# Second-layer weight products moved to a three-term float32r split, with the weight staging, split and folded-weight buffers relocated in SBUF

A Trainium2 kernel in raw Bass, reviewed for correctness before it was run.

## The reference

~~~python
import numpy as np
import jax
import jax.numpy as jnp
def _softmax(x, axis=-1):
    return jax.nn.softmax(x, axis=axis)
def _gelu(x):
    return jax.nn.gelu(x, approximate=True)
def _silu(x):
    return jax.nn.silu(x)
def _sigmoid(x):
    return jax.nn.sigmoid(x)
def _layernorm(x, axis=-1, eps=1e-05):
    m = jnp.mean(x, axis=axis, keepdims=True)
    v = jnp.var(x, axis=axis, keepdims=True)
    return (x - m) / jnp.sqrt(v + eps)
def _scatter_add(tgt, idx, src, axis=0):
    return tgt.at[idx].add(src)
def _segment_sum(src, seg, n):
    return jax.ops.segment_sum(src, seg, n)
kernel_name = 'mk_rec_standalone_d1_rec_r8_721921'
def setup_inputs(seed: int=0):
    np.random.seed(seed)
    _w = jnp.asarray
    def _rec_inputs():
        import jax
        import jax.numpy as jnp
        _rk = jax.random.key(seed)
        r_inputs = -0.000886322 + 1.00077 * jax.random.normal(jax.random.fold_in(_rk, 1), (512, 26, 32), jnp.float32)
        return r_inputs
    r_inputs = _rec_inputs()
    def _L0_rec_setup():
        import jax, jax.numpy as jnp
        import numpy as np
        M_FIELDS = 26
        H1 = 128
        H2 = 128
        BATCH = 256
        EMB_K = 32
        def _cin_layer(x_prev, x0, W, b):
            return jnp.einsum('bik,bjk,hij->bhk', x_prev, x0, W) + b[None, :, None]
        key = jax.random.key(seed)
        k0, k1, k2, k3, k4 = jax.random.split(key, 5)
        inputs = jax.random.normal(k0, (BATCH, M_FIELDS, EMB_K), dtype=jnp.float32)
        W1 = jax.random.normal(k1, (H1, M_FIELDS, M_FIELDS), dtype=jnp.float32) * 0.05
        b1 = jax.random.normal(k2, (H1,), dtype=jnp.float32) * 0.05
        W2 = jax.random.normal(k3, (H2, H1, M_FIELDS), dtype=jnp.float32) * 0.05
        b2 = jax.random.normal(k4, (H2,), dtype=jnp.float32) * 0.05
        return {'inputs': inputs, 'W1': W1, 'b1': b1, 'W2': W2, 'b2': b2}
    _L0_rec_all = _L0_rec_setup()
    _L0_rec_in = {k: v for k, v in _L0_rec_all.items() if k in ('W1', 'b1', 'W2', 'b2')}
    del _L0_rec_all
    return {'r_inputs': r_inputs, 'L0_rec_W1': _L0_rec_in['W1'], 'L0_rec_b1': _L0_rec_in['b1'], 'L0_rec_W2': _L0_rec_in['W2'], 'L0_rec_b2': _L0_rec_in['b2']}
def reference(r_inputs, L0_rec_W1, L0_rec_b1, L0_rec_W2, L0_rec_b2):
    import jax
    import jax.numpy as jnp
    def _L0_rec_ref(inputs, W1, b1, W2, b2):
        import jax, jax.numpy as jnp
        import numpy as np
        M_FIELDS = 26
        H1 = 128
        H2 = 128
        BATCH = 256
        EMB_K = 32
        def _cin_layer(x_prev, x0, W, b):
            return jnp.einsum('bik,bjk,hij->bhk', x_prev, x0, W) + b[None, :, None]
        x1 = _cin_layer(inputs, inputs, W1, b1)
        x2 = _cin_layer(x1, inputs, W2, b2)
        res = jnp.concatenate([x1, x2], axis=1)
        return jnp.sum(res, axis=-1)
    y = _L0_rec_ref(r_inputs, L0_rec_W1, L0_rec_b1, L0_rec_W2, L0_rec_b2)
    return y
_drawn_inputs = setup_inputs
def setup_inputs(seed=0):
    import zlib
    import numpy as np
    out = dict(_drawn_inputs(seed))
    spreads = {}
    factors = {}
    for name, (base, spread) in spreads.items():
        noise = np.random.default_rng([zlib.crc32(name.encode()), seed]).standard_normal(out[name].shape)
        drawn = base * np.exp(spread * noise) if base else spread * noise
        out[name] = jnp.asarray(drawn.astype(out[name].dtype))
    for name, factor in factors.items():
        out[name] = (out[name] * factor).astype(out[name].dtype)
    return out
~~~

## The kernel before

This version passed the check below.

~~~python
from contextlib import ExitStack
import numpy as np
import concourse.bass as bass
from concourse import mybir
F32 = mybir.dt.float32
ACT = mybir.ActivationFunctionType
ALU = mybir.AluOpType
BATCH, M, K = 512, 26, 32
H = 128
MC = M + 1
BL = 128 // K
GROUPS = BATCH // BL
GB = 16
BLOCKS = GROUPS // GB
HALF = M // 2
def tri(n):
    return n * (n + 1) // 2
def tet(n):
    return n * (n + 1) * (n + 2) // 6
FIELD_PAIRS = tri(HALF)
SIZES = [FIELD_PAIRS, FIELD_PAIRS + 1 + HALF]
CC = FIELD_PAIRS
COLS = [0, SIZES[0]]
PAIRS = sum(SIZES)
CROSS = HALF * HALF
W_SIZES = [FIELD_PAIRS, FIELD_PAIRS + 1]
W_COLS = [0, FIELD_PAIRS + CROSS]
WEIGHTS = sum(W_SIZES) + CROSS
INNER = tet(HALF)
SPARE = 128 - FIELD_PAIRS
HIGH_TILES = -(-INNER // 128)
HIGH_ROWS = -(-INNER // HIGH_TILES)
INNER_CUTS = [list(range(0, INNER, rows)) + [INNER] for rows in (SPARE, HIGH_ROWS)]
LOW_ROWS = [FIELD_PAIRS + r1 - r0 for r0, r1 in zip(INNER_CUTS[0], INNER_CUTS[0][1:])]
def common_pieces(starts, cuts):
    return [(max(a0, b0), min(a1, b1), i, t)
            for i, (a0, a1) in enumerate(zip(starts, starts[1:]))
            for t, (b0, b1) in enumerate(zip(cuts, cuts[1:])) if max(a0, b0) < min(a1, b1)]
INNER_MOVES = [common_pieces([tet(k) for k in range(HALF + 1)], cuts) for cuts in INNER_CUTS]
SECOND_ROW = [SIZES[0], SIZES[1], 0]
SECOND_CUTS = [0, 128 - SIZES[0], 256 - PAIRS, CROSS]
SECOND_MOVES = common_pieces([HALF * a for a in range(HALF + 1)], SECOND_CUTS)
SECOND_ROWS = [128, 128, CROSS - SECOND_CUTS[2]]
assert len(LOW_ROWS) == HALF and SECOND_ROWS[2] <= 128
BANK = 512
BANKS = 8
WIDTH = BL * MC
PER_BANK = BANK // WIDTH
FILLS = 2 * GB // PER_BANK
C_PER_BANK = BANK // H
SLOTS = [HALF, HALF + 1]
LOW_FILLS = [(s, min(s + C_PER_BANK, HALF)) for s in range(0, HALF, C_PER_BANK)]
C_FILLS = LOW_FILLS + [(HALF, HALF + 1)]
D_FILL = FILLS
BLOCK1_FILL = D_FILL + M
C_FILL = BLOCK1_FILL + FILLS
REST_FILL = C_FILL + len(C_FILLS) - 2 * FILLS
SUM_BANKS = [REST_FILL % BANKS, (REST_FILL + 1) % BANKS]
EVACUATED_D = D_FILL + 2 * M
BLOCK1_EVACUATED = BLOCK1_FILL + M
C_EVACUATED = C_FILL + M
REST_EVACUATED = REST_FILL + M
INNER_FILL = REST_FILL + FILLS * BLOCKS + 2
LOW_TURN = 6
assert GB % PER_BANK == 0 and FILLS % BANKS == 0 and max(SIZES) <= 128 and HIGH_TILES <= C_PER_BANK
INNER_EVACUATED = REST_EVACUATED + FILLS * BLOCKS
HIGH_EVACUATED = INNER_EVACUATED - FILLS // 2
def build(nc, x_cols, w_pairs, w1_t, w2_t, b2, eye, factors, out_t):
    with ExitStack() as ctx:
        def sb(name, shape):
            return ctx.enter_context(nc.sbuf_tensor(name, shape, F32))
        def sem(name):
            return ctx.enter_context(nc.semaphore(name))
        x_dense = sb("x_dense", [128, GROUPS, MC])
        x_diag = sb("x_diag", [128, 2, BL, GB, MC])
        slot0 = sb("slot0", [128, GB * PAIRS])
        slot1 = sb("slot1", [128, GB * PAIRS])
        prods = [s[:, :].rearrange("p (g n) -> p g n", n=PAIRS) for s in (slot0, slot1)]
        moments = sb("moments", [128, 2 * MC, BATCH])
        w_sum = sb("w_sum", [128, WEIGHTS])
        u_t = sb("u_t", [128, 3, H])
        w2s = sb("w2s", [128, M, H])
        ident = sb("ident", [128, H])
        b2_raw = sb("b2_raw", [128, 1])
        b2_k = sb("b2_k", [128, 1])
        warm = sb("warm", [128, 1])
        factor = sb("factor", [128, HALF + 1 + HIGH_TILES])
        coef = sb("coef", [128, sum(SLOTS) + HIGH_TILES, H])
        d_own = [sb(f"d_own{n}", [128, HALF, W_SIZES[n]]) for n in range(2)]
        ps = ctx.enter_context(nc.psum_tensor("ps", [128, BANKS, BANK], F32))
        raw = coef[:, :, :].rearrange("p s h -> p (s h)")
        NW, NU = 2 * WEIGHTS, 2 * 3 * H
        w_raw = raw[:, 0:NW].rearrange("p (a n) -> p a n", a=2)
        u_t_raw = raw[:, NW:NW + NU].rearrange("p (a n h) -> p a n h", a=2, h=H)
        late = BATCH // 2
        d_cross = moments[:, 0:M, late:late + CROSS].rearrange("p j (a b) -> p j a b", b=HALF)
        d_other = [moments[:, M + HALF * (1 - n):M + HALF * (2 - n),
                           late + SIZES[1]:late + SIZES[1] + W_SIZES[n]]
                   for n in range(2)]
        high_sum = moments[:, M + HALF:M + HALF + SLOTS[1], late:late + SIZES[1]]
        w2_flat = w2s[:, :, :].rearrange("p j h -> p (j h)")
        low_sum = w2_flat[:, 0:HALF * 128].rearrange("p (s r) -> p s r", r=128)
        second = w2_flat[:, HALF * 128:HALF * 128 + BATCH]
        NG = HIGH_TILES * BATCH
        x_flat = x_dense[:, :, :].rearrange("p g m -> p (g m)")
        gathered = x_flat[:, 0:NG].rearrange("p (t b) -> p t b", b=BATCH)
        inner_sum = [x_flat[:, NG + n * INNER:NG + (n + 1) * INNER] for n in range(2)]
        res = slot0[:, 0:2 * BATCH].rearrange("p (a b) -> p a b", a=2)
        w_loaded = sem("w_loaded")
        w2_loaded = sem("w2_loaded")
        small_loaded = sem("small_loaded")
        x_first = sem("x_first")
        x_second = sem("x_second")
        x_rest = sem("x_rest")
        diag_zeroed = sem("diag_zeroed")
        diag_copied = sem("diag_copied")
        diag_loaded = [sem("diag_loaded0"), sem("diag_loaded1")]
        w_summed = sem("w_summed")
        constant_zeroed = sem("constant_zeroed")
        cross_part = sem("cross_part")
        own_kept = sem("own_kept")
        inner_part = sem("inner_part")
        inner_ready = sem("inner_ready")
        low_ready = sem("low_ready")
        gathered_low = [sem(f"gathered_low{m}") for m in range(len(LOW_FILLS))]
        gathered_high = sem("gathered_high")
        ones_set = sem("ones_set")
        high_summed = sem("high_summed")
        low_summed = sem("low_summed")
        high_prods0 = sem("high_prods0")
        low_prods0 = sem("low_prods0")
        prods_ready = sem("prods_ready")
        weights_filled = sem("weights_filled")
        filled = sem("filled")
        evacuated = sem("evacuated")
        cross_ready = sem("cross_ready")
        first_sum = sem("first_sum")
        second_sum = sem("second_sum")
        b2_ready = sem("b2_ready")
        res_ready = sem("res_ready")
        stored = sem("stored")
        def bank(n):
            return ps[:, n % BANKS, :]
        def half_products(eng, t, slot, n, g0=0, g1=GB):
            x = x_dense[:, bass.ds(t * GB + g0, g1 - g0), :]
            lo = n * HALF
            out = prods[slot][:, g0:g1, COLS[n]:COLS[n] + SIZES[n]]
            for b in range(HALF):
                last = eng.tensor_tensor(
                    out[:, :, tri(b):tri(b + 1)], x[:, :, lo:lo + b + 1],
                    x[:, :, lo + b:lo + b + 1].to_broadcast([128, g1 - g0, b + 1]), ALU.mult)
            if n:
                last = eng.tensor_tensor(
                    out[:, :, CC + 1:], x[:, :, HALF:M],
                    x[:, :, M:MC].to_broadcast([128, g1 - g0, HALF]), ALU.mult)
            return last
        block = ctx.enter_context(nc.Block())
        @block.sync
        def _(sp):
            def load_diag(t, slot):
                for bl in range(BL):
                    rows = slice(K * bl, K * (bl + 1))
                    sp.dma_start(x_diag[rows, slot, bl].rearrange("p g m -> p (g m)"),
                                 x_cols[rows, bass.ds(t * (GB * MC), GB * MC)]).then_inc(diag_loaded[slot], 16)
            sp.dma_start(x_flat[:, 0:GB * MC], x_cols[:, 0:GB * MC]).then_inc(x_first, 16)
            sp.dma_start(raw[:, 0:NW], w_pairs).then_inc(w_loaded, 16)
            sp.dma_start(x_flat[:, GB * MC:2 * GB * MC], x_cols[:, GB * MC:2 * GB * MC]).then_inc(x_second, 16)
            sp.dma_start(w2_flat, w2_t).then_inc(w2_loaded, 16)
            sp.dma_start(raw[:, NW:NW + NU], w1_t).then_inc(small_loaded, 16)
            sp.dma_start(ident[:, :], eye).then_inc(small_loaded, 16)
            sp.dma_start(b2_raw[:, :], b2).then_inc(small_loaded, 16)
            sp.dma_start(factor[:, :], factors).then_inc(small_loaded, 16)
            sp.wait_ge(diag_zeroed, 2)
            load_diag(1, 1)
            sp.dma_start(x_flat[:, 2 * GB * MC:], x_cols[:, 2 * GB * MC:]).then_inc(x_rest, 16)
            with sp.Fori(1, BLOCKS // 2) as i:
                for slot in range(2):
                    sp.wait_ge(filled, i * (2 * FILLS) + (slot - 1) * FILLS)
                    load_diag(2 * i + slot, slot)
            def gather_high(moves):
                for r0, r1, k, t in moves:
                    row = r0 - INNER_CUTS[1][t]
                    sp.dma_start(gathered[row:row + r1 - r0, t, :],
                                 moments[r0 - tet(k):r1 - tet(k), MC + HALF + k, :]).then_inc(gathered_high, 16)
            sp.wait_ge(prods_ready, 2 * (BLOCKS - 1))
            sp.wait_ge(evacuated, HIGH_EVACUATED)
            gather_high([move for move in INNER_MOVES[1] if move[3] == 0])
            sp.wait_ge(evacuated, INNER_EVACUATED)
            for r0, r1, k, t in INNER_MOVES[0]:
                row = FIELD_PAIRS + r0 - INNER_CUTS[0][t]
                sp.dma_start(moments[row:row + r1 - r0, HALF + t, :], moments[r0 - tet(k):r1 - tet(k), k, :]
                             ).then_inc(gathered_low[t // C_PER_BANK], 16)
            gather_high([move for move in INNER_MOVES[1] if move[3] > 0])
            for n in range(2):
                sp.wait_ge(res_ready, n + 1)
                sp.dma_start(out_t[n], res[:, n, :]).then_inc(stored, 16)
            sp.wait_ge(stored, 32)
        @block.gpsimd
        def _(pool):
            nc.gpsimd.memset(x_diag[:, 0], 0.0).then_inc(diag_zeroed, 1)
            pool.wait_ge(x_first, 16)
            half_products(nc.gpsimd, 0, 0, 0).then_inc(low_prods0, 1)
            nc.gpsimd.memset(x_diag[:, 1], 0.0).then_inc(diag_zeroed, 1)
            nc.gpsimd.memset(high_sum[:, 0:HALF, CC:CC + 1], 0.0).then_inc(constant_zeroed, 1)
            nc.gpsimd.memset(high_sum[:, HALF, 0:CC + 1], 0.0).then_inc(constant_zeroed, 1)
            pool.wait_ge(evacuated, HIGH_EVACUATED)
            places = (moments[:, M, :], moments[:, MC + M, :], second)
            for r0, r1, a, t in SECOND_MOVES:
                row = SECOND_ROW[t] + r0 - SECOND_CUTS[t]
                b = CC + 1 + r0 - HALF * a
                pool.dma_start(places[t][row:row + r1 - r0, :],
                               moments[b:b + r1 - r0, MC + a, :]).then_inc(cross_ready, 16)
        @block.vector
        def _(dve):
            for p in prods:
                nc.vector.memset(p[:, :, COLS[1] + CC:COLS[1] + CC + 1], 1.0).then_inc(ones_set, 1)
            dve.wait_ge(x_first, 16)
            half_products(nc.vector, 0, 0, 1, 0, GB // 2).then_inc(high_prods0, 1)
            half_products(nc.vector, 0, 0, 1, GB // 2, GB).then_inc(high_prods0, 1)
            dve.wait_ge(w_loaded, 16)
            nc.vector.tensor_tensor(w_sum[:, :], w_raw[:, 0, :], w_raw[:, 1, :], ALU.add).then_inc(w_summed, 1)
            dve.wait_ge(x_second, 16)
            for n in (1, 0):
                half_products(nc.vector, 1, 1, n).then_inc(prods_ready, 1)
            dve.wait_ge(small_loaded, 64)
            nc.vector.tensor_tensor(u_t[:, :, :], u_t_raw[:, 0], u_t_raw[:, 1], ALU.add).then_inc(w_summed, 1)
            nc.vector.tensor_scalar(b2_k[:, :], b2_raw[:, :], float(K), None, ALU.mult).then_inc(b2_ready, 1)
            for j in range(M):
                n = j // HALF
                dve.wait_ge(evacuated, D_FILL + 2 * (j + 1))
                nc.vector.tensor_copy(
                    d_own[n][:, j % HALF, :],
                    bank(D_FILL + j)[:, W_COLS[n]:W_COLS[n] + W_SIZES[n]]).then_inc(own_kept, 1)
                if n:
                    c = j - HALF
                    nc.vector.tensor_tensor(low_sum[:, :, tri(c):tri(c + 1)],
                                            d_cross[:, c, 0:c + 1, :].rearrange("p a b -> p b a"),
                                            d_cross[:, 0:c + 1, c, :].rearrange("p a b -> p b a"), ALU.add)
                    last = nc.vector.tensor_tensor(high_sum[:, 0:HALF, tri(c):tri(c + 1)],
                                                   d_cross[:, HALF + c, :, 0:c + 1],
                                                   d_cross[:, HALF:HALF + c + 1, :, c].rearrange("p b a -> p a b"),
                                                   ALU.add)
            last.then_inc(cross_part, 1)
            dve.wait_ge(cross_part, 1)
            dve.wait_ge(constant_zeroed, 2)
            dve.wait_ge(own_kept, M)
            nc.vector.tensor_copy(high_sum[:, HALF, CC + 1:], d_own[1][:, :, CC]).then_inc(high_summed, 1)
            for n, sums, summed in ((1, high_sum, high_summed), (0, low_sum, low_summed)):
                part = sums[:, 0:HALF, 0:W_SIZES[n]]
                nc.vector.tensor_tensor(part, part, d_other[n], ALU.add).then_inc(summed, 1)
            dve.wait_ge(x_rest, 16)
            with dve.Fori(1, BLOCKS // 2) as i:
                for slot in range(2):
                    t = 2 * i + slot
                    for f, n in enumerate((1, 0)):
                        dve.wait_ge(filled, t * FILLS + ((f + 1) * (FILLS // 2) - 2 * FILLS))
                        half_products(nc.vector, t, slot, n).then_inc(prods_ready, 1)
            dve.wait_ge(prods_ready, 2 * (BLOCKS - 1))
            for n in range(2):
                d = d_own[n]
                for k in range(HALF):
                    for j in range(k + 1):
                        at = tet(k) + tri(j)
                        last = nc.vector.tensor_tensor(inner_sum[n][:, at:at + j + 1],
                                                       d[:, j, tri(k):tri(k) + j + 1],
                                                       d[:, 0:j + 1, tri(k) + j], ALU.add)
                last.then_inc(inner_part, 1)
                dve.wait_ge(inner_part, n + 1)
                for k in range(HALF):
                    part = inner_sum[n][:, tet(k):tet(k + 1)]
                    last = nc.vector.tensor_tensor(part, part, d[:, k, 0:tri(k + 1)], ALU.add)
                last.then_inc(inner_ready, 1)
                if n == 0:
                    dve.wait_ge(inner_ready, 1)
                    dve.wait_ge(low_summed, 1)
                    whole = INNER // SPARE
                    nc.vector.tensor_copy(low_sum[:, 0:whole, FIELD_PAIRS:],
                                          inner_sum[0][:, 0:whole * SPARE].rearrange("p (s r) -> p s r", r=SPARE))
                    nc.vector.tensor_copy(low_sum[:, whole, FIELD_PAIRS:LOW_ROWS[whole]],
                                          inner_sum[0][:, whole * SPARE:]).then_inc(low_ready, 1)
        @block.tensor
        def _(pe):
            def fill_banks(slot, fills, first_bank, left=None, before=None):
                for f in fills:
                    n = 1 - f // (FILLS // 2)
                    if left is not None:
                        pe.wait_ge(left, before + (f + 1 - BANKS))
                    for g in range(PER_BANK):
                        gg = f % (FILLS // 2) * PER_BANK + g
                        last = nc.tensor.matmul(
                            bank(first_bank + f)[0:SIZES[n], g * WIDTH:(g + 1) * WIDTH],
                            prods[slot][:, gg, COLS[n]:COLS[n] + SIZES[n]],
                            x_diag[:, slot, :, gg, :], start=True, stop=True)
                    last.then_inc(filled, 1)
            def block_moments(slot, first_bank, left, before, ready, diag_count):
                pe.wait_ge(diag_loaded[slot], diag_count)
                for n in range(2):
                    pe.wait_ge(prods_ready, ready + n)
                    fill_banks(slot, range(n * (FILLS // 2), (n + 1) * (FILLS // 2)), first_bank, left, before)
            pe.wait_ge(ones_set, 2)
            pe.wait_ge(diag_copied, BL)
            for part in range(2):
                pe.wait_ge(high_prods0, part + 1)
                fill_banks(0, range(part * (FILLS // 4), (part + 1) * (FILLS // 4)), 0)
            pe.wait_ge(low_prods0, 1)
            fill_banks(0, range(FILLS // 2, FILLS), 0)
            pe.wait_ge(w_summed, 1)
            pe.wait_ge(w2_loaded, 16)
            for j in range(M):
                n = D_FILL + j
                if j >= BANKS:
                    pe.wait_ge(own_kept, j - BANKS + 1)
                else:
                    pe.wait_ge(evacuated, n - BANKS + 1)
                nc.tensor.matmul(bank(n)[:, 0:WEIGHTS], w2s[:, j, :], w_sum[:, :],
                                 start=True, stop=True).then_inc(weights_filled, 1)
            block_moments(1, BLOCK1_FILL, own_kept, M, 1, 16 * BL)
            def turn(fill, pieces):
                for i, piece in enumerate(pieces):
                    last = nc.tensor.transpose(bank(fill)[0:piece.shape[1], i * H:(i + 1) * H], piece,
                                               ident[:, :])
                last.then_inc(weights_filled, 1)
            pe.wait_ge(small_loaded, 64)
            pe.wait_ge(high_summed, 2)
            for m, (s0, s1) in enumerate(C_FILLS):
                pe.wait_ge(evacuated, C_EVACUATED + m - BANKS + 1)
                turn(C_FILL + m, [high_sum[:, s, 0:W_SIZES[1] if s < HALF else SIZES[1]] for s in range(s0, s1)])
            with pe.Fori(1, BLOCKS // 2) as i:
                for slot in range(2):
                    block_moments(slot, REST_FILL, evacuated, i * (2 * FILLS) + (REST_EVACUATED + FILLS * slot),
                                  i * 4 + (2 * slot - 1), (i + slot) * (16 * BL))
            def add(rows, slot, values, first=False, last=False):
                return nc.tensor.matmul(ps[:, SUM_BANKS[1], :], coef[0:rows, slot, :], values[0:rows, :],
                                        start=first, stop=last)
            pe.wait_ge(evacuated, HIGH_EVACUATED)
            for s in range(SLOTS[1]):
                if s == LOW_TURN:
                    pe.wait_ge(evacuated, INNER_EVACUATED)
                    pe.wait_ge(low_ready, 1)
                    for m, (s0, s1) in enumerate(LOW_FILLS):
                        turn(INNER_FILL + m, [low_sum[:, l, 0:LOW_ROWS[l]] for l in range(s0, s1)])
                rows, third = (W_SIZES[1], s) if s < HALF else (SIZES[1], M)
                add(rows, HALF + s, moments[:, MC + third, :], first=s == 0)
            for m, (s0, s1) in enumerate(LOW_FILLS):
                pe.wait_ge(gathered_low[m], 16 * sum(t // C_PER_BANK == m for _, _, _, t in INNER_MOVES[0]))
                for s in range(s0, s1):
                    pe.wait_ge(evacuated, INNER_EVACUATED + s + 1)
                    add(LOW_ROWS[s], s, moments[:, HALF + s, :])
                if m == 0:
                    pe.wait_ge(w_summed, 2)
                    pe.wait_ge(cross_ready, 16 * len(SECOND_MOVES))
                    for t, values in enumerate((moments[:, M, :], moments[:, MC + M, :], second)):
                        last = nc.tensor.matmul(ps[:, SUM_BANKS[0], :], u_t[0:SECOND_ROWS[t], t, :],
                                                values[0:SECOND_ROWS[t], :], start=t == 0, stop=t == 2)
                    last.then_inc(first_sum, 1)
                if m == 1:
                    pe.wait_ge(inner_ready, 2)
                    turn(INNER_FILL + len(LOW_FILLS),
                         [inner_sum[1][:, r0:r1] for r0, r1 in zip(INNER_CUTS[1], INNER_CUTS[1][1:])])
            pe.wait_ge(evacuated, INNER_EVACUATED + HALF + HIGH_TILES)
            pe.wait_ge(gathered_high, 16 * len(INNER_MOVES[1]))
            for t in range(HIGH_TILES):
                last = add(INNER_CUTS[1][t + 1] - INNER_CUTS[1][t], sum(SLOTS) + t, gathered[:, t, :],
                           last=t == HIGH_TILES - 1)
            last.then_inc(second_sum, 1)
        @block.scalar
        def _(act):
            act.wait_ge(ones_set, 2)
            nc.scalar.activation(warm[:, :], prods[1][:, 0, COLS[1] + CC:COLS[1] + CC + 1], ACT.Copy)
            act.wait_ge(diag_zeroed, 1)
            act.wait_ge(x_first, 16)
            for bl in range(BL):
                rows = slice(K * bl, K * (bl + 1))
                nc.scalar.activation(x_diag[rows, 0, bl], x_dense[rows, 0:GB, :], ACT.Copy
                                     ).then_inc(diag_copied, 1)
            def keep_moments(t, first_bank):
                nb = PER_BANK * BL
                f = 0
                for n in (1, 0):
                    for q in range(GB // PER_BANK):
                        act.wait_ge(filled, t * FILLS + (f + 1))
                        nc.scalar.activation(
                            moments[0:SIZES[n], MC * n:MC * (n + 1), bass.ds(t * (GB * BL) + q * nb, nb)],
                            bank(first_bank + f)[0:SIZES[n], 0:PER_BANK * WIDTH].rearrange(
                                "p (b m) -> p m b", m=MC), ACT.Copy).then_inc(evacuated, 1)
                        f += 1
            keep_moments(0, 0)
            for j in range(M):
                act.wait_ge(weights_filled, j + 1)
                n = 1 - j // HALF
                nc.scalar.activation(moments[:, j, late:late + CROSS],
                                     bank(D_FILL + j)[:, FIELD_PAIRS:FIELD_PAIRS + CROSS],
                                     ACT.Copy).then_inc(evacuated, 1)
                nc.scalar.activation(d_other[n][:, j % HALF, :],
                                     bank(D_FILL + j)[:, W_COLS[n]:W_COLS[n] + W_SIZES[n]],
                                     ACT.Copy).then_inc(evacuated, 1)
            keep_moments(1, BLOCK1_FILL)
            act.wait_ge(small_loaded, 64)
            act.wait_ge(w_summed, 2)
            for m, (s0, s1) in enumerate(C_FILLS):
                act.wait_ge(weights_filled, M + m + 1)
                rows = W_SIZES[1] if s0 < HALF else SIZES[1]
                nc.scalar.activation(
                    coef[0:rows, HALF + s0:HALF + s1, :].rearrange("p s h -> p (s h)"),
                    bank(C_FILL + m)[0:rows, 0:(s1 - s0) * H], ACT.Copy,
                    scale=factor[0:rows, HALF:HALF + 1]).then_inc(evacuated, 1)
            with act.Fori(1, BLOCKS // 2) as i:
                for slot in range(2):
                    keep_moments(2 * i + slot, REST_FILL)
            def keep_turned(fill, rows, place, slot, column):
                nc.scalar.activation(coef[0:rows, slot, :], bank(fill)[0:rows, place * H:(place + 1) * H],
                                     ACT.Copy, scale=factor[0:rows, column:column + 1]).then_inc(evacuated, 1)
            for m, (s0, s1) in enumerate(LOW_FILLS):
                act.wait_ge(weights_filled, M + len(C_FILLS) + m + 1)
                for s in range(s0, s1):
                    keep_turned(INNER_FILL + m, LOW_ROWS[s], s - s0, s, s)
            act.wait_ge(weights_filled, M + len(C_FILLS) + len(LOW_FILLS) + 1)
            for t in range(HIGH_TILES):
                keep_turned(INNER_FILL + len(LOW_FILLS), INNER_CUTS[1][t + 1] - INNER_CUTS[1][t], t,
                            sum(SLOTS) + t, HALF + 1 + t)
            act.wait_ge(first_sum, 1)
            nc.scalar.activation(res[:, 0, :], ps[:, SUM_BANKS[0], :], ACT.Copy).then_inc(res_ready, 1)
            act.wait_ge(b2_ready, 1)
            act.wait_ge(second_sum, 1)
            nc.scalar.activation(res[:, 1, :], ps[:, SUM_BANKS[1], :], ACT.Identity,
                                 bias=b2_k[:, 0:1]).then_inc(res_ready, 1)
def kernel(r_inputs, L0_rec_W1, L0_rec_b1, L0_rec_W2, L0_rec_b2):
    import concourse.bacc as bacc
    from concourse.bass_utils import run_bass_kernel_spmd
    x, w1, b1, w2, b2 = (np.asarray(a) for a in (r_inputs, L0_rec_W1, L0_rec_b1, L0_rec_W2, L0_rec_b2))
    x_cols = np.ones((BL, K, GROUPS, MC), np.float32)
    x_cols[..., :M] = x.reshape(GROUPS, BL, M, K).transpose(1, 3, 0, 2)
    pairs = np.zeros((2, H, WEIGHTS), np.float32)
    for n, lo in enumerate((0, HALF)):
        for b in range(HALF):
            at = W_COLS[n] + tri(b)
            pairs[0, :, at:at + b + 1] = w1[:, lo:lo + b + 1, lo + b]
            pairs[1, :, at:at + b + 1] = w1[:, lo + b, lo:lo + b + 1]
    pairs[0, :, W_COLS[1] + CC] = b1
    cross = pairs[:, :, FIELD_PAIRS:FIELD_PAIRS + CROSS]
    cross[0] = w1[:, :HALF, HALF:].reshape(H, CROSS)
    cross[1] = w1[:, HALF:, :HALF].transpose(0, 2, 1).reshape(H, CROSS)
    w1_t = np.zeros((128, 2, 3, H), np.float32)
    for n in range(2):
        w1_t[:W_SIZES[n], :, n, :] = pairs[:, :, W_COLS[n]:W_COLS[n] + W_SIZES[n]].transpose(2, 0, 1)
        for b in range(HALF):
            w1_t[tri(b) + b, 1, n, :] = 0.0
    for t in range(3):
        part = cross[:, :, SECOND_CUTS[t]:SECOND_CUTS[t + 1]].transpose(2, 0, 1)
        w1_t[SECOND_ROW[t]:SECOND_ROW[t] + len(part), :, t, :] = part
    factors = np.ones((128, HALF + 1 + HIGH_TILES), np.float32)
    for b in range(HALF):
        factors[tri(b) + b, :HALF + 1] = 1 / 2
    times = np.array([(1, 2, 6)[3 - len({i, j, k})] for k in range(HALF) for j in range(k + 1)
                      for i in range(j + 1)], np.float32)
    for n, (row, column) in enumerate(((FIELD_PAIRS, 0), (0, HALF + 1))):
        for t, (r0, r1) in enumerate(zip(INNER_CUTS[n], INNER_CUTS[n][1:])):
            factors[row:row + r1 - r0, column + t] = 1 / times[r0:r1]
    arrays = {
        "x_cols": x_cols.reshape(128, GROUPS * MC),
        "w_pairs": pairs.transpose(1, 0, 2).reshape(H, -1),
        "w1_t": w1_t.reshape(128, -1),
        "w2_t": w2.transpose(1, 2, 0).reshape(H, M * H),
        "b2": b2.reshape(H, 1),
        "eye": np.eye(H, dtype=np.float32),
        "factors": factors,
    }
    arrays = {name: np.ascontiguousarray(a) for name, a in arrays.items()}
    nc = bacc.Bacc("TRN2", target_bir_lowering=False, num_devices=1)
    args = [nc.dram_tensor(name, a.shape, F32, kind="ExternalInput").ap() for name, a in arrays.items()]
    out = nc.dram_tensor("out_t", (2, H, BATCH), F32, kind="ExternalOutput").ap()
    build(nc, *args, out)
    got = run_bass_kernel_spmd(nc, [arrays], core_ids=[0]).results[0]["out_t"]
    return np.ascontiguousarray(got.transpose(2, 0, 1).reshape(BATCH, 2 * H))
~~~

## The change

The products of `w2` with the paired first-layer weights ran as full fp32 matmuls. This version splits both operands into a rounded float32r part and a float32r remainder, then accumulates hi·hi + hi·lo + lo·hi in one PSUM group per field. ScalarE rounds `w2` in seven parts between the block 0 evacuations, GpSimd forms the remainders, and VectorE splits the paired weights. To make room, raw weights land in columns of `moments` that are not needed until block 2. `low_sum` and `coef` take over the space of the split `w2`, and `second` moves into slot 0 of `x_diag`.

~~~diff
--- before.py
+++ after.py
@@ -2,8 +2,9 @@
 import numpy as np
 import concourse.bass as bass
 from concourse import mybir
 F32 = mybir.dt.float32
+F32R = mybir.dt.float32r
 ACT = mybir.ActivationFunctionType
 ALU = mybir.AluOpType
 BATCH, M, K = 512, 26, 32
 H = 128
@@ -25,8 +26,12 @@
 CROSS = HALF * HALF
 W_SIZES = [FIELD_PAIRS, FIELD_PAIRS + 1]
 W_COLS = [0, FIELD_PAIRS + CROSS]
 WEIGHTS = sum(W_SIZES) + CROSS
+W_ROWS = -(-WEIGHTS // 128)
+PART = 4
+W2_LOADS = [(0, M // PART // 2 * PART), (M // PART // 2 * PART, M)]
+W2_PARTS = [(j, min(j + PART, M)) for j in range(0, M, PART)]
 INNER = tet(HALF)
 SPARE = 128 - FIELD_PAIRS
 HIGH_TILES = -(-INNER // 128)
 HIGH_ROWS = -(-INNER // HIGH_TILES)
@@ -61,62 +66,70 @@
 C_EVACUATED = C_FILL + M
 REST_EVACUATED = REST_FILL + M
 INNER_FILL = REST_FILL + FILLS * BLOCKS + 2
 LOW_TURN = 6
+assert len(W2_PARTS) < FILLS
 assert GB % PER_BANK == 0 and FILLS % BANKS == 0 and max(SIZES) <= 128 and HIGH_TILES <= C_PER_BANK
 INNER_EVACUATED = REST_EVACUATED + FILLS * BLOCKS
 HIGH_EVACUATED = INNER_EVACUATED - FILLS // 2
 def build(nc, x_cols, w_pairs, w1_t, w2_t, b2, eye, factors, out_t):
     with ExitStack() as ctx:
-        def sb(name, shape):
-            return ctx.enter_context(nc.sbuf_tensor(name, shape, F32))
+        def sb(name, shape, dtype=F32):
+            return ctx.enter_context(nc.sbuf_tensor(name, shape, dtype))
         def sem(name):
             return ctx.enter_context(nc.semaphore(name))
         x_dense = sb("x_dense", [128, GROUPS, MC])
         x_diag = sb("x_diag", [128, 2, BL, GB, MC])
         slot0 = sb("slot0", [128, GB * PAIRS])
         slot1 = sb("slot1", [128, GB * PAIRS])
         prods = [s[:, :].rearrange("p (g n) -> p g n", n=PAIRS) for s in (slot0, slot1)]
         moments = sb("moments", [128, 2 * MC, BATCH])
-        w_sum = sb("w_sum", [128, WEIGHTS])
+        w_hi = sb("w_hi", [128, W_ROWS, 128], F32R)
+        w_lo = sb("w_lo", [128, W_ROWS, 128], F32R)
         u_t = sb("u_t", [128, 3, H])
-        w2s = sb("w2s", [128, M, H])
         ident = sb("ident", [128, H])
         b2_raw = sb("b2_raw", [128, 1])
         b2_k = sb("b2_k", [128, 1])
         warm = sb("warm", [128, 1])
         factor = sb("factor", [128, HALF + 1 + HIGH_TILES])
+        d_own = [sb(f"d_own{n}", [128, HALF, W_SIZES[n]]) for n in range(2)]
+        with (nc.sbuf_tensor("w2_hi", [128, M, H], F32R) as w2_hi,
+              nc.sbuf_tensor("w2_lo", [128, M, H], F32R) as w2_lo):
+            pass
+        low_sum = sb("low_sum", [128, HALF, 128])
         coef = sb("coef", [128, sum(SLOTS) + HIGH_TILES, H])
-        d_own = [sb(f"d_own{n}", [128, HALF, W_SIZES[n]]) for n in range(2)]
         ps = ctx.enter_context(nc.psum_tensor("ps", [128, BANKS, BANK], F32))
-        raw = coef[:, :, :].rearrange("p s h -> p (s h)")
-        NW, NU = 2 * WEIGHTS, 2 * 3 * H
-        w_raw = raw[:, 0:NW].rearrange("p (a n) -> p a n", a=2)
-        u_t_raw = raw[:, NW:NW + NU].rearrange("p (a n h) -> p a n h", a=2, h=H)
+        early = 2 * GB * BL
+        raw = moments[:, :, early:early + H]
+        w2_raw = raw[:, 0:M, :]
+        w_raw = raw[:, M:M + 2 * W_ROWS, :]
+        w_sum = w_raw[:, 0:W_ROWS, :]
+        u_t_raw = raw[:, M + 2 * W_ROWS:M + 2 * W_ROWS + 6, :]
         late = BATCH // 2
         d_cross = moments[:, 0:M, late:late + CROSS].rearrange("p j (a b) -> p j a b", b=HALF)
         d_other = [moments[:, M + HALF * (1 - n):M + HALF * (2 - n),
                            late + SIZES[1]:late + SIZES[1] + W_SIZES[n]]
                    for n in range(2)]
         high_sum = moments[:, M + HALF:M + HALF + SLOTS[1], late:late + SIZES[1]]
-        w2_flat = w2s[:, :, :].rearrange("p j h -> p (j h)")
-        low_sum = w2_flat[:, 0:HALF * 128].rearrange("p (s r) -> p s r", r=128)
-        second = w2_flat[:, HALF * 128:HALF * 128 + BATCH]
+        second = x_diag[:, 0].rearrange("p a g m -> p (a g m)")[:, 0:BATCH]
         NG = HIGH_TILES * BATCH
         x_flat = x_dense[:, :, :].rearrange("p g m -> p (g m)")
         gathered = x_flat[:, 0:NG].rearrange("p (t b) -> p t b", b=BATCH)
         inner_sum = [x_flat[:, NG + n * INNER:NG + (n + 1) * INNER] for n in range(2)]
         res = slot0[:, 0:2 * BATCH].rearrange("p (a b) -> p a b", a=2)
         w_loaded = sem("w_loaded")
-        w2_loaded = sem("w2_loaded")
+        w2_loaded = [sem("w2_loaded0"), sem("w2_loaded1")]
+        w2_hi_ready = sem("w2_hi_ready")
+        w2_lo_ready = sem("w2_lo_ready")
         small_loaded = sem("small_loaded")
         x_first = sem("x_first")
         x_second = sem("x_second")
         x_rest = sem("x_rest")
         diag_zeroed = sem("diag_zeroed")
         diag_copied = sem("diag_copied")
         diag_loaded = [sem("diag_loaded0"), sem("diag_loaded1")]
-        w_summed = sem("w_summed")
+        w_split = sem("w_split")
+        u_ready = sem("u_ready")
         constant_zeroed = sem("constant_zeroed")
         cross_part = sem("cross_part")
         own_kept = sem("own_kept")
         inner_part = sem("inner_part")
@@ -162,12 +175,14 @@
                     rows = slice(K * bl, K * (bl + 1))
                     sp.dma_start(x_diag[rows, slot, bl].rearrange("p g m -> p (g m)"),
                                  x_cols[rows, bass.ds(t * (GB * MC), GB * MC)]).then_inc(diag_loaded[slot], 16)
             sp.dma_start(x_flat[:, 0:GB * MC], x_cols[:, 0:GB * MC]).then_inc(x_first, 16)
-            sp.dma_start(raw[:, 0:NW], w_pairs).then_inc(w_loaded, 16)
+            sp.dma_start(w_raw, w_pairs.rearrange("p (r c) -> p r c", c=128)).then_inc(w_loaded, 16)
             sp.dma_start(x_flat[:, GB * MC:2 * GB * MC], x_cols[:, GB * MC:2 * GB * MC]).then_inc(x_second, 16)
-            sp.dma_start(w2_flat, w2_t).then_inc(w2_loaded, 16)
-            sp.dma_start(raw[:, NW:NW + NU], w1_t).then_inc(small_loaded, 16)
+            for part, (j0, j1) in enumerate(W2_LOADS):
+                sp.dma_start(w2_raw[:, j0:j1, :], w2_t[:, j0 * H:j1 * H].rearrange("p (r c) -> p r c", c=H)
+                             ).then_inc(w2_loaded[part], 16)
+            sp.dma_start(u_t_raw, w1_t.rearrange("p (r c) -> p r c", c=H)).then_inc(small_loaded, 16)
             sp.dma_start(ident[:, :], eye).then_inc(small_loaded, 16)
             sp.dma_start(b2_raw[:, :], b2).then_inc(small_loaded, 16)
             sp.dma_start(factor[:, :], factors).then_inc(small_loaded, 16)
             sp.wait_ge(diag_zeroed, 2)
@@ -199,8 +214,12 @@
         def _(pool):
             nc.gpsimd.memset(x_diag[:, 0], 0.0).then_inc(diag_zeroed, 1)
             pool.wait_ge(x_first, 16)
             half_products(nc.gpsimd, 0, 0, 0).then_inc(low_prods0, 1)
+            for m, (j0, j1) in enumerate(W2_PARTS):
+                pool.wait_ge(w2_hi_ready, m + 1)
+                nc.gpsimd.tensor_tensor(w2_lo[:, j0:j1, :], w2_raw[:, j0:j1, :], w2_hi[:, j0:j1, :].bitcast(F32),
+                                        ALU.subtract).then_inc(w2_lo_ready, 1)
             nc.gpsimd.memset(x_diag[:, 1], 0.0).then_inc(diag_zeroed, 1)
             nc.gpsimd.memset(high_sum[:, 0:HALF, CC:CC + 1], 0.0).then_inc(constant_zeroed, 1)
             nc.gpsimd.memset(high_sum[:, HALF, 0:CC + 1], 0.0).then_inc(constant_zeroed, 1)
             pool.wait_ge(evacuated, HIGH_EVACUATED)
@@ -217,14 +236,19 @@
             dve.wait_ge(x_first, 16)
             half_products(nc.vector, 0, 0, 1, 0, GB // 2).then_inc(high_prods0, 1)
             half_products(nc.vector, 0, 0, 1, GB // 2, GB).then_inc(high_prods0, 1)
             dve.wait_ge(w_loaded, 16)
-            nc.vector.tensor_tensor(w_sum[:, :], w_raw[:, 0, :], w_raw[:, 1, :], ALU.add).then_inc(w_summed, 1)
+            nc.vector.tensor_tensor(w_sum, w_sum, w_raw[:, W_ROWS:, :], ALU.add).then_inc(w_split, 1)
+            dve.wait_ge(w_split, 1)
+            nc.vector.tensor_copy(w_hi[:, :, :], w_sum).then_inc(w_split, 1)
+            dve.wait_ge(w_split, 2)
+            nc.vector.tensor_tensor(w_lo[:, :, :], w_sum, w_hi[:, :, :].bitcast(F32), ALU.subtract
+                                    ).then_inc(w_split, 1)
             dve.wait_ge(x_second, 16)
             for n in (1, 0):
                 half_products(nc.vector, 1, 1, n).then_inc(prods_ready, 1)
             dve.wait_ge(small_loaded, 64)
-            nc.vector.tensor_tensor(u_t[:, :, :], u_t_raw[:, 0], u_t_raw[:, 1], ALU.add).then_inc(w_summed, 1)
+            nc.vector.tensor_tensor(u_t[:, :, :], u_t_raw[:, 0:3, :], u_t_raw[:, 3:6, :], ALU.add).then_inc(u_ready, 1)
             nc.vector.tensor_scalar(b2_k[:, :], b2_raw[:, :], float(K), None, ALU.mult).then_inc(b2_ready, 1)
             for j in range(M):
                 n = j // HALF
                 dve.wait_ge(evacuated, D_FILL + 2 * (j + 1))
@@ -303,18 +327,22 @@
                 pe.wait_ge(high_prods0, part + 1)
                 fill_banks(0, range(part * (FILLS // 4), (part + 1) * (FILLS // 4)), 0)
             pe.wait_ge(low_prods0, 1)
             fill_banks(0, range(FILLS // 2, FILLS), 0)
-            pe.wait_ge(w_summed, 1)
-            pe.wait_ge(w2_loaded, 16)
+            pe.wait_ge(w_split, 3)
             for j in range(M):
                 n = D_FILL + j
+                if j % PART == 0:
+                    pe.wait_ge(w2_lo_ready, j // PART + 1)
                 if j >= BANKS:
                     pe.wait_ge(own_kept, j - BANKS + 1)
                 else:
                     pe.wait_ge(evacuated, n - BANKS + 1)
-                nc.tensor.matmul(bank(n)[:, 0:WEIGHTS], w2s[:, j, :], w_sum[:, :],
-                                 start=True, stop=True).then_inc(weights_filled, 1)
+                out = bank(n)[:, 0:WEIGHTS]
+                hi, lo = (w[:, :, :].rearrange("p r c -> p (r c)")[:, 0:WEIGHTS] for w in (w_hi, w_lo))
+                nc.tensor.matmul(out, w2_hi[:, j, :], hi, start=True, stop=False)
+                nc.tensor.matmul(out, w2_hi[:, j, :], lo, start=False, stop=False)
+                nc.tensor.matmul(out, w2_lo[:, j, :], hi, start=False, stop=True).then_inc(weights_filled, 1)
             block_moments(1, BLOCK1_FILL, own_kept, M, 1, 16 * BL)
             def turn(fill, pieces):
                 for i, piece in enumerate(pieces):
                     last = nc.tensor.transpose(bank(fill)[0:piece.shape[1], i * H:(i + 1) * H], piece,
@@ -346,9 +374,9 @@
                 for s in range(s0, s1):
                     pe.wait_ge(evacuated, INNER_EVACUATED + s + 1)
                     add(LOW_ROWS[s], s, moments[:, HALF + s, :])
                 if m == 0:
-                    pe.wait_ge(w_summed, 2)
+                    pe.wait_ge(u_ready, 1)
                     pe.wait_ge(cross_ready, 16 * len(SECOND_MOVES))
                     for t, values in enumerate((moments[:, M, :], moments[:, MC + M, :], second)):
                         last = nc.tensor.matmul(ps[:, SUM_BANKS[0], :], u_t[0:SECOND_ROWS[t], t, :],
                                                 values[0:SECOND_ROWS[t], :], start=t == 0, stop=t == 2)
@@ -372,20 +400,23 @@
             for bl in range(BL):
                 rows = slice(K * bl, K * (bl + 1))
                 nc.scalar.activation(x_diag[rows, 0, bl], x_dense[rows, 0:GB, :], ACT.Copy
                                      ).then_inc(diag_copied, 1)
-            def keep_moments(t, first_bank):
+            def keep_bank(t, f, first_bank):
                 nb = PER_BANK * BL
-                f = 0
-                for n in (1, 0):
-                    for q in range(GB // PER_BANK):
-                        act.wait_ge(filled, t * FILLS + (f + 1))
-                        nc.scalar.activation(
-                            moments[0:SIZES[n], MC * n:MC * (n + 1), bass.ds(t * (GB * BL) + q * nb, nb)],
-                            bank(first_bank + f)[0:SIZES[n], 0:PER_BANK * WIDTH].rearrange(
-                                "p (b m) -> p m b", m=MC), ACT.Copy).then_inc(evacuated, 1)
-                        f += 1
-            keep_moments(0, 0)
+                n, q = 1 - f // (FILLS // 2), f % (FILLS // 2)
+                act.wait_ge(filled, t * FILLS + (f + 1))
+                nc.scalar.activation(
+                    moments[0:SIZES[n], MC * n:MC * (n + 1), bass.ds(t * (GB * BL) + q * nb, nb)],
+                    bank(first_bank + f)[0:SIZES[n], 0:PER_BANK * WIDTH].rearrange("p (b m) -> p m b", m=MC),
+                    ACT.Copy).then_inc(evacuated, 1)
+            for f in range(FILLS):
+                keep_bank(0, f, 0)
+                if f and f <= len(W2_PARTS):
+                    j0, j1 = W2_PARTS[f - 1]
+                    act.wait_ge(w2_loaded[j1 > W2_LOADS[0][1]], 16)
+                    nc.scalar.activation(w2_hi[:, j0:j1, :], w2_raw[:, j0:j1, :], ACT.Copy
+                                         ).then_inc(w2_hi_ready, 1)
             for j in range(M):
                 act.wait_ge(weights_filled, j + 1)
                 n = 1 - j // HALF
                 nc.scalar.activation(moments[:, j, late:late + CROSS],
@@ -393,11 +424,11 @@
                                      ACT.Copy).then_inc(evacuated, 1)
                 nc.scalar.activation(d_other[n][:, j % HALF, :],
                                      bank(D_FILL + j)[:, W_COLS[n]:W_COLS[n] + W_SIZES[n]],
                                      ACT.Copy).then_inc(evacuated, 1)
-            keep_moments(1, BLOCK1_FILL)
+            for f in range(FILLS):
+                keep_bank(1, f, BLOCK1_FILL)
             act.wait_ge(small_loaded, 64)
-            act.wait_ge(w_summed, 2)
             for m, (s0, s1) in enumerate(C_FILLS):
                 act.wait_ge(weights_filled, M + m + 1)
                 rows = W_SIZES[1] if s0 < HALF else SIZES[1]
                 nc.scalar.activation(
@@ -405,9 +436,10 @@
                     bank(C_FILL + m)[0:rows, 0:(s1 - s0) * H], ACT.Copy,
                     scale=factor[0:rows, HALF:HALF + 1]).then_inc(evacuated, 1)
             with act.Fori(1, BLOCKS // 2) as i:
                 for slot in range(2):
-                    keep_moments(2 * i + slot, REST_FILL)
+                    for f in range(FILLS):
+                        keep_bank(2 * i + slot, f, REST_FILL)
             def keep_turned(fill, rows, place, slot, column):
                 nc.scalar.activation(coef[0:rows, slot, :], bank(fill)[0:rows, place * H:(place + 1) * H],
                                      ACT.Copy, scale=factor[0:rows, column:column + 1]).then_inc(evacuated, 1)
             for m, (s0, s1) in enumerate(LOW_FILLS):
@@ -429,9 +461,9 @@
     from concourse.bass_utils import run_bass_kernel_spmd
     x, w1, b1, w2, b2 = (np.asarray(a) for a in (r_inputs, L0_rec_W1, L0_rec_b1, L0_rec_W2, L0_rec_b2))
     x_cols = np.ones((BL, K, GROUPS, MC), np.float32)
     x_cols[..., :M] = x.reshape(GROUPS, BL, M, K).transpose(1, 3, 0, 2)
-    pairs = np.zeros((2, H, WEIGHTS), np.float32)
+    pairs = np.zeros((2, H, W_ROWS * 128), np.float32)
     for n, lo in enumerate((0, HALF)):
         for b in range(HALF):
             at = W_COLS[n] + tri(b)
             pairs[0, :, at:at + b + 1] = w1[:, lo:lo + b + 1, lo + b]
~~~

## The check

The check is the build for the chip, then a run in the instruction-level simulator with its race detector on. The run must end, and the outputs must be finite and agree with the reference within bounds. The ways it can end:

A. it passes
B. a data race: two accesses to the same memory (SBUF, PSUM or DRAM) that nothing orders, a PSUM bank conflict among them
C. a semaphore race: a wait that different increments can meet, or an increment or clear that is not ordered with a wait and can change what the wait sees
D. deadlock or hang: instructions wait on each other for ever, whether the build finds the cycle, the simulator stops, or the run times out
E. NaN or inf turns up in an output or on the way
F. wrong values: finite, but they differ from the reference by more than the check allows
G. a read of memory that was never written or still holds another tile's data, or an access out of bounds
H. the build refuses the kernel: no space, an operand or instruction that the hardware rules do not allow, or a check of the builder such as low-precision accumulation
I. the chip stops the program with an error

## The review, before the run

Constants: WEIGHTS = 352, W_ROWS = 3, FILLS = 8, W2_LOADS = (0,12),(12,26). There are seven W2_PARTS. INNER_EVACUATED = 121 and HIGH_EVACUATED = 117.

**Space.** The peak comes before the `with` that holds `w2_hi` and `w2_lo` closes: about 204.7 KB per partition against about 212,800 usable bytes. The old layout needed about 205.6 KB. After release, `low_sum` (6,656 B) and `coef` (15,872 B) fit within the 26,624 B released.

**`low_sum` over `w2_hi`.** This place deserves the least trust.
- With ascending allocation, `low_sum` covers exactly `w2_hi[:, 0:13, :]`.
- DVE first writes it at j = 13, after `evacuated` reaches 8 + 28 = 36. That means ACT saw `weights_filled` at 14, so all matmuls up to j = 13 have read their operands.
- GpSimd reads of those rows end before PE passes `w2_lo_ready` ≥ 4 at j = 12.

**`coef` over the rest of `w2_hi` and part of `w2_lo`.** ACT first writes it after `weights_filled` ≥ 27, when every D matmul is complete. Dropping the ACT wait on `w_summed` is sound because raw weights no longer sit in `coef`.

**Raw weights in `moments[:, :, 128:256]`.**
- Blocks 0 and 1 write columns 0–127. `d_cross`, `d_other` and `high_sum` start at 256 or later.
- Block 2 is the first to overwrite the staging columns.
- The ACT reads are ordered before it through `w2_hi_ready`, GpSimd, `w2_lo_ready`, PE and `weights_filled`. GpSimd reads reach ACT through `w2_lo_ready` 7, PE and `weights_filled`.
- `w_sum` reads reach it through `w_split` 3. The `u_t_raw` read precedes `high_summed` on DVE, which PE awaits before the C transposes that ACT awaits.
- The later gather DMAs into these rows come later still.

**`second` in `x_diag[:, 0]`.** The last reader of slot 0 is block 6. GpSimd issues its DMAs after `evacuated` ≥ 117, halfway through block 7, which uses slot 1. The last slot 0 load was consumed before that. The matmul reads only rows 0–108, all written by the moves.

**Split chain.**
- ACT waits on the right load: `j1 > 12` selects the second semaphore, and no part straddles 12.
- GpSimd waits `w2_hi_ready` m + 1, which also orders it after the load.
- PE waits `w2_lo_ready` j//4 + 1, at most 7, which equals the increments given.
- DVE waits on its own `w_split` before each dependent step. Each new compute semaphore has one incrementing engine, and each `w2_loaded` has one DMA.

**Deadlock.** The second diagonal memset now follows the seven subtracts, so SP's `diag_zeroed` 2 waits for all `w2` parts. Those need ACT to reach f = 7, hence PE fills 0–7. Those fills need block 0 products, diagonal copies and loads issued earlier. Nothing returns to the second memset. D banks 0–7 wait `evacuated` j + 1, which the interleaved loop supplies.

**Evacuation rewrite.** `n = 1 - f // 4` and `q = f % 4` reproduce the old order. Counts on `evacuated` are unchanged because the new ACT copies use another semaphore.

**PSUM.** The three matmuls form one start/stop group in one bank, 352 columns wide. `weights_filled` hangs on the last. PSUM (Partial Sum Buffer), in the Trainium skill, requires the first matmul of a group to reset the written bits; `start=True` does so.

**Layouts.** `w_pairs` is [128, 768], viewed as six rows of 128. Rows 0–2 and 3–5 are the two addends, padding is zero, and `w1_t` matches. Both `w2_t` slices line up with `w2_raw`.

**Build rules.** All matmul operands of the new product are float32r, written by instructions with float32r outputs. Elementwise reads of the hi parts go through `bitcast(F32)`. The remaining doubt is an unstated operand rule, for example a GpSimd write of float32r, or use of handles after their `with` closes.

**Numerics.** The remainder is formed in fp32 and then rounded; only lo·lo is dropped, so the result stays close to fp32.

Chances: A 82, B 5, C 1, D 1, E 1, F 3, G 1, H 5, I 1.

Forecast: A

## The result

The version passed the check.

## Why

The pass, with the race detector on, fits the orderings below. They are read from the code. The only run shown of this version is the pass, and none leaves a part out.

**Reused space under `low_sum`.** The `with` around `w2_hi` and `w2_lo` closes at once, so later allocations may take that space while both tensors are still in use. With ascending addresses, `low_sum` lies on `w2_hi` rows 0–12.

DVE first writes it at j = 13, in `if n:`, after `dve.wait_ge(evacuated, D_FILL + 2 * (j + 1))`, which is 36. ACT reaches 36 only after `weights_filled` 14, so PE has finished j = 0 to 13. PE passed `w2_lo_ready` 4 at j = 12, so the GpSimd reads of these rows are over too.

A small slip would be to allocate `coef` before `low_sum`. Then `low_sum` would begin at byte 15,872 and cover rows 5–17 of `w2_lo`. DVE could write rows 14–17 before PE read them (not run).

**`coef`.** It covers the rest of `w2_hi` and rows 0–17 of `w2_lo`. Its first write follows `act.wait_ge(weights_filled, M + m + 1)`, at least 27, when all 26 products are done. The removed wait on `w_summed` guarded raw weights that used to lie in `coef`; they no longer do.

**Staging in `moments`.** `early` is 128 and the staging ends at 256. Blocks 0 and 1 write columns 0–127, and the product evacuations start at `late`, 256. Block 2 is the first to overwrite the staging columns.

Before that, ACT has waited for the transposes of `high_sum`. PE started those after `high_summed` 2, which DVE gives after its `u_t` add. The GpSimd subtractions are covered by `w2_lo_ready` and `weights_filled`.

Staging at column 0 would have put block 0's evacuations on raw weights (not run).

**Loads of `w2`.** Each of the two DMAs has its own semaphore, and the cut at 12 falls between parts. With one shared semaphore, increments of both DMAs could meet a wait for 16 before the first had landed (not run).

**Deadlock.** In GpSimd's order the second `x_diag` memset follows the seven subtractions, and SP waits for it with `sp.wait_ge(diag_zeroed, 2)`. The subtractions need ACT copies up to f = 7. Those need block 0's fills and the `w2` loads, which SP issues before that wait. No edge leads back.

**PSUM and numbers.** The three matmuls write the same 352 columns of one bank, in order, with `start` only on the first and the increment only on the last. `start=True` on the second would have discarded hi·hi (not run). Each remainder comes from subtracting the stored hi part, so whatever the first rounding drops is carried into lo, up to lo's own rounding to float32r, and of the four partial products only lo·lo is left out.

**Not settled.** The pass does not show the addresses chosen, how much float32r rounds in the simulator, or the margin to the bound. Nor is any gain in time shown.

## On a chip

How the chip's ScalarE, VectorE and GpSimd round a float32r output, and how exact its float32r matmul is, rest on nothing shown, so the error of the three-term sum there is open. The PSUM part stands better: by PSUM (Partial Sum Buffer) in the Trainium skill, the first matmul clears the written bits of its bank over the quadrants written, and here all three matmuls write the same 128 partitions and columns.

## The review in hindsight

The forecast was right. The deciding step was the count under "`low_sum` over `w2_hi`": it turned `evacuated` 36 into `weights_filled` 14, set that against rows 0–12, and remembered GpSimd as a second reader of the same rows. The trace of the dropped `w_summed` wait, with `u_t_raw` followed through `high_summed` to the C transposes, was equally needed.

Two places are thinner. The overlap argument starts from "With ascending allocation", which no printed line proves. Another placement, such as `low_sum` on the last thirteen rows of `w2_lo`, would not be covered by the same wait, so the conclusion is conditional there. The numerics line says "close to fp32" without putting a size on the rounding or on the dropped lo·lo term.

The doubts held back for the build, a GpSimd write of float32r and handles used after their `with` closes, were fair, and the passing build answers them for this kernel.

## What to carry to other kernels

When a tensor is released early so that another can take its bytes, map the new tensor onto the old one row by row, and for each overlapped row find the wait that puts its last read or write, by every engine, before the first new write. Moving a staging buffer also changes which waits are needed: for a removed wait, check that the old overlap is gone or otherwise ordered, and that the new place is ordered by another chain. Give each DMA in flight its own semaphore when a consumer needs one of them and does not wait for the total of all, since by DMA: Bandwidth & Descriptors in the Trainium skill a shared count can be met by the other transfer's increments.
